# A change to a kernel

A Trainium2 kernel in Tile. Each change is traced through the code before it is run; then its result is given, and at the end why.

## The inputs

The reference program's inputs, by name, type and shape:

~~~text
x: float32 [1, 256, 256, 128]
L0_conv_mask: float32 [1, 256, 256]
L0_conv_ln_w: float32 [128]
L0_conv_ln_b: float32 [128]
L0_conv_w_tri: float32 [128, 4]
L0_conv_w_q: float32 [128, 128]
L0_conv_w_k: float32 [128, 128]
L0_conv_w_v: float32 [128, 128]
L0_conv_w_g: float32 [128, 128]
L0_conv_b_g: float32 [128]
L0_conv_w_o: float32 [128, 128]
L0_conv_b_o: float32 [128]
L1_conv_Wa1: float32 [128, 16]
L1_conv_ba1: float32 [16]
L1_conv_Wa2: float32 [128, 16]
L1_conv_ba2: float32 [16]
L1_conv_Wb1: float32 [128, 16]
L1_conv_bb1: float32 [16]
L1_conv_Wb2: float32 [128, 16]
L1_conv_bb2: float32 [16]
L1_conv_ln2_g: float32 [16]
L1_conv_ln2_b: float32 [16]
L1_conv_Wg: float32 [128, 128]
L1_conv_bg: float32 [128]
L1_conv_Wz: float32 [16, 128]
L1_conv_bz: float32 [128]
L2_conv_ln_in_w: float32 [128]
L2_conv_ln_in_b: float32 [128]
L2_conv_Wga: float32 [128, 128]
L2_conv_bga: float32 [128]
L2_conv_Wla: float32 [128, 128]
L2_conv_bla: float32 [128]
L2_conv_Wgb: float32 [128, 128]
L2_conv_bgb: float32 [128]
L2_conv_Wlb: float32 [128, 128]
L2_conv_blb: float32 [128]
L2_conv_ln_o_w: float32 [128]
L2_conv_ln_o_b: float32 [128]
L2_conv_Wgo: float32 [128, 128]
L2_conv_bgo: float32 [128]
L2_conv_Wlo: float32 [128, 128]
L2_conv_blo: float32 [128]
L3_conv_w1: float32 [1, 9, 128, 1]
L3_conv_b1: float32 [1]
L3_conv_w2: float32 [1, 9, 128, 128]
L3_conv_b2: float32 [128]
~~~

## The kernel

This version passes the check below. Parts that the changes do not touch are left out, as marked.

~~~python
from contextlib import ExitStack
import concourse.bass as bass
import concourse.tile as tile
from concourse import mybir
from concourse.masks import make_identity
from concourse._compat import with_exitstack
F32 = mybir.dt.float32
AF = mybir.ActivationFunctionType
ALU = mybir.AluOpType
AX = mybir.AxisListType
DRAM = bass.MemoryType.DRAM
PSUM = bass.MemoryType.PSUM
P = 128
N = 256
D = 128
T = N * N
SC = 2048
NSC = T // SC
CK = 512
NH = 4
HC = 32
PAD = 1024
EPS = 1e-5
INF = 1e9
TAPS = 9
@with_exitstack
def kernel_body(ctx: ExitStack, tc: tile.TileContext, a: dict, out: bass.AP):
    nc = tc.nc
    x_tok = a["x"].rearrange("b i j d -> (b i j) d")
    out_tok = out.rearrange("b i j d -> (b i j) d")
    dram = ctx.enter_context(tc.tile_pool(name="dram", bufs=1, space=DRAM))
    def rows(name, n):
        return dram.tile([n, T + PAD], F32, name=name)[:, 0:T]
    xT = rows("xT", D)
    triD = dram.tile([5, T], F32, name="triD")
    rsD = dram.tile([1, T], F32, name="rsD")
    mbD = dram.tile([N, N], F32, name="mbD")
    x1T = rows("x1T", D)
    abD = rows("abD", 32)
    znD = rows("znD", 16)
    x2T = rows("x2T", D)
    aD = dram.tile([P, D, 2 * N], F32, name="aD")
    bD = dram.tile([P, D, 2 * N], F32, name="bD")
    vrD = dram.tile([1, T], F32, name="vrD")
    rs2D = dram.tile([1, T], F32, name="rs2D")
    rkD = dram.tile([1, T], F32, name="rkD")
    kD = rows("kD", D)
    x3T = rows("x3T", D)
    NP = N + 8
    SP_ = (N + 2) * NP
# ... lines 51 to 58 stand in the diff
    ones = const.tile([P, P], F32, name="ones")
    nc.gpsimd.memset(ones, 1.0)
    gmat = const.tile([P, 32, 4], F32, name="gmat")
    nc.gpsimd.memset(gmat, 0.25)
    for sign, base in ((1, 0), (-1, 3)):
        nc.gpsimd.affine_select(
            out=gmat, in_=gmat, compare_op=ALU.is_ge, fill=0.0, base=base,
            pattern=[[-4 * sign, 32], [0, 4]], channel_multiplier=sign,
        )
    gmat = gmat.rearrange("p a b -> p (a b)")
    epst = const.tile([P, 1], F32, name="epst")
    nc.vector.memset(epst, EPS)
    def weight(name):
        src = a[name]
        t = const.tile([src.shape[0], src.shape[1]], F32, name=name + "_sb")
        nc.gpsimd.dma_start(t, src)
        return t
    def column(name):
        src = a[name]
        t = const.tile([src.shape[0], 1], F32, name=name + "_sb")
        nc.gpsimd.dma_start(t, src.unsqueeze(1))
        return t
    ln_w, ln_b = column("L0_conv_ln_w"), column("L0_conv_ln_b")
    b_g, b_o = column("L0_conv_b_g"), column("L0_conv_b_o")
    wo = weight("L0_conv_w_o")
    w0 = const.tile([P, 4 * D + NH], F32, name="w0")
    for i, n in enumerate(("q", "k", "v", "g", "tri")):
        nc.gpsimd.dma_start(w0[:, i * D : min((i + 1) * D, 4 * D + NH)], a[f"L0_conv_w_{n}"])
    u1 = const.tile([P, 32], F32, name="u1")
    u2 = const.tile([P, 32], F32, name="u2")
    ub1 = const.tile([P, 1], F32, name="ub1")
    ub2 = const.tile([P, 1], F32, name="ub2")
    for t, b, i in ((u1, ub1, "1"), (u2, ub2, "2")):
        for j, ab in enumerate("ab"):
            nc.gpsimd.dma_start(t[:, 16 * j : 16 * j + 16], a[f"L1_conv_W{ab}{i}"])
            for q in range(4):
                nc.gpsimd.dma_start(
                    b[32 * q + 16 * j : 32 * q + 16 * j + 16, :], a[f"L1_conv_b{ab}{i}"].unsqueeze(1)
                )
    wg1, bg1 = weight("L1_conv_Wg"), column("L1_conv_bg")
    wz0, bz0 = weight("L1_conv_Wz"), column("L1_conv_bz")
    ln2b = column("L1_conv_ln2_b")
    wz4 = const.tile([P, D], F32, name="wz4")
    nc.vector.memset(wz4, 0.0)
    g4 = const.tile([P, 1], F32, name="g4")
    nc.vector.memset(g4, 0.0)
    for q in range(4):
        nc.gpsimd.dma_start(wz4[32 * q : 32 * q + 16, :], a["L1_conv_Wz"])
        nc.gpsimd.dma_start(g4[32 * q : 32 * q + 16, :], a["L1_conv_ln2_g"].unsqueeze(1))
    lniw, lnib = column("L2_conv_ln_in_w"), column("L2_conv_ln_in_b")
    lnow, lnob = column("L2_conv_ln_o_w"), column("L2_conv_ln_o_b")
    W2 = ("ga", "la", "gb", "lb", "go", "lo")
    w2 = const.tile([P, 6, D], F32, name="w2")
    b2w = const.tile([P, 6], F32, name="b2w")
    for i, n in enumerate(W2):
        nc.gpsimd.dma_start(w2[:, i, :], a[f"L2_conv_W{n}"])
        nc.gpsimd.dma_start(b2w[:, i : i + 1], a[f"L2_conv_b{n}"].unsqueeze(1))
    sel = const.tile([P, 32], F32, name="sel")
    nc.vector.tensor_tensor(sel, ident[:, 0:32], ident[:, 32:64], ALU.add)
    nc.vector.tensor_tensor(sel, sel, ident[:, 64:96], ALU.add)
    nc.vector.tensor_tensor(sel, sel, ident[:, 96:128], ALU.add)
    w1 = const.tile([P, 32], F32, name="w1")
    nc.vector.memset(w1, 0.0)
    with nc.allow_non_contiguous_dma(reason="1152 weights"):
        nc.gpsimd.dma_start(w1[:, :TAPS], a["L3_conv_w1"].rearrange("a t c o -> c (a t o)"))
    b1 = const.tile([P, 1], F32, name="b1")
    nc.gpsimd.dma_start(b1, a["L3_conv_b1"].unsqueeze(0).to_broadcast([P, 1]))
# ... lines 126 to 128 left out
    fill = const.tile([TAPS, 2, 8], F32, name="fill")
    nc.vector.memset(fill[:, 0, :], 0.0)
    nc.vector.memset(fill[:, 1, :], -1e30)
    wsum = const.tile([P, TAPS], F32, name="wsum")
    kcol = const.tile([P, 3], F32, name="kcol")
    def store_groups(queue, dst, s, src):
        queue.dma_start(dst[:, s * SC : (s + 1) * SC].rearrange("c (q t) -> q c t", q=4), src)
# ... lines 136 to 139 left out
    def gn_groups(mv, name):
        with tc.tile_pool(name=name + "_ps", bufs=1, space=PSUM) as ps, tc.tile_pool(
# ... lines 142 to 158 left out
    def new_stats(name):
        return stats_pool.tile([P, T // CK, 6], F32, name=name, tag="gn_stats")
# ... lines 161 to 171 left out
    with tc.tile_pool(name="x0", bufs=1) as xres, tc.tile_pool(name="p0", bufs=3) as sb:
        held = {s: xres.tile([P, SC], F32, name=f"x0_{s}") for s in range(RES, NSC)}
        with tc.tile_pool(name="p0ps", bufs=6, space=PSUM) as ps:
            for s in range(NSC):
# ... lines 176 to 180 left out
                for c in range(4):
                    pt = ps.tile([P, P, 4], F32, name="p0_t")
                    for k in range(4):
                        nc.tensor.transpose(pt[:, :, k], xt[:, c, k, :], ident)
# ... lines 185 to 189 left out
        with tc.tile_pool(name="f0", bufs=1) as fsb, tc.tile_pool(name="f0ps", bufs=1, space=PSUM) as ps:
            cen = fsb.tile([P, P], F32, name="f0_c")
            nc.vector.tensor_scalar(cen, ident, -1.0 / D, None, ALU.add)
# ... lines 193 to 196 left out
            for lo, hi in ((0, 4 * D), (4 * D, 4 * D + NH)):
                pc = ps.tile([P, hi - lo], F32, name="f0_pc", tag=f"f0_pc{lo}")
                nc.tensor.matmul(pc, lhsT=cen, rhs=wa[:, lo:hi], start=True, stop=True)
                nc.vector.tensor_copy(w0c[:, lo:hi], pc)
# ... lines 201 to 212 left out
            for lo, hi in ((0, 4), (4, 6)):
                pc = ps.tile([P, (hi - lo) * D], F32, name="f0_pc2", tag=f"f0_pc2{lo}")
                nc.tensor.matmul(
                    pc, lhsT=cen, rhs=wa2[:, lo:hi, :].rearrange("p w d -> p (w d)"), start=True, stop=True
                )
                nc.vector.tensor_copy(w2c_[:, lo:hi, :].rearrange("p w d -> p (w d)"), pc)
# ... lines 219 to 224 left out
            pb2 = ps.tile([P, TAPS + 1], F32, name="f0_ps", tag="f0_pb2")
            nc.tensor.matmul(pb2[:, :TAPS], lhsT=ones, rhs=w1[:, :TAPS], start=True, stop=True)
            nc.vector.tensor_copy(wsum, pb2[:, :TAPS])
            pk = pb2[:, TAPS : TAPS + 1]
            nc.tensor.matmul(pk, lhsT=w2c, rhs=b2, start=True, stop=True)
            nc.vector.tensor_scalar(kcol[:, 0:1], b2, -1.0, None, ALU.mult)
            nc.vector.scalar_tensor_tensor(kcol[:, 1:2], pk, -1.0, b2, ALU.mult, ALU.subtract)
# ... lines 232 to 254 left out
        with tc.tile_pool(name="p1", bufs=2) as wk_sb, tc.tile_pool(
            name="p1ps", bufs=4, space=PSUM
        ) as ps, tc.tile_pool(name="p1pe", bufs=1, space=PSUM) as psE:
# ... lines 258 to 268 left out
            with tc.manual_schedule():
                sums = []
                for i, s in enumerate(order):
# ... lines 272 to 291 left out
                    while len(sums) > (i < NSC - 1):
                        j, sq = sums.pop(0)
# ... lines 294 to 306 left out
            nc.vector.tensor_tensor(var, e2, mean, ALU.subtract)
# ... lines 308 to 315 left out
    rzD = dram.tile([N // 4, 16, N], F32, name="rzD")
# ... lines 317 to 321 left out
    with tc.tile_pool(name="p2c", bufs=1) as cs:
        triT = cs.tile([P, NH, 2, N], F32, name="triT")
        mbT = cs.tile([P, 2, N], F32, name="mbT")
        with tc.tile_pool(name="p2i", bufs=1) as sb, tc.tile_pool(name="p2ips", bufs=2, space=PSUM) as ps:
# ... lines 326 to 338 left out
            for src, dst, h in [(tri[:, h, :, :], triT[:, h, :, :], h) for h in range(NH)] + [(mk, mbT, None)]:
                pt = ps.tile([P, 2, N], F32, name="p2i_t")
                for u in range(2):
                    for t in range(2):
                        nc.tensor.transpose(pt[:, u, t * P : (t + 1) * P], src[:, t, u * P : (u + 1) * P], ident)
# ... lines 344 to 358 left out
        with tc.tile_pool(name="p2", bufs=2) as sb, tc.tile_pool(name="p2e", bufs=6) as eb, tc.tile_pool(
            name="p2S", bufs=2, space=PSUM
        ) as psS, tc.tile_pool(name="p2z", bufs=1, space=PSUM) as psZ, tc.tile_pool(
            name="p2M", bufs=3, space=PSUM
        ) as psM, tc.manual_schedule():
            groups = {}
            rows = {}
            def load(g):
# ... lines 367 to 370 left out
                nc.sync.dma_start(rs, rsD[:, gs].to_broadcast([P, GT]))
# ... lines 372 to 435 left out
            def attend(i0):
# ... lines 437 to 446 left out
                                start=(u == 0), stop=(u == 1),
                            )
                if r0_ == 0:
                    t["z"] = psZ.tile([P, N], F32, name="p2_z")
                for r in (r0_, r0_ + 1):
                    _, es = rows.pop(g * G + r)
                    for h in range(NH):
                        hp = slice(h * HC, (h + 1) * HC)
                        nc.tensor.matmul(
                            t["z"][hp, :], lhsT=hot[:, r, :], rhs=es[:, h, :], start=(r == 0), stop=(r == G - 1)
                        )
            def gate(i0):
                g, r = divmod(i0, G)
                t = groups[g]
                rs_ = slice(r * N, (r + 2) * N)
                nc.vector.scalar_tensor_tensor(
                    t["u"][:, rs_], t["g"][:, rs_], 1.0, t["o"].rearrange("p r n -> p (r n)"), ALU.add, ALU.mult
                )
                if r == 0:
                    return
                rz = sb.tile([P, N], F32, name="p2_rz")
                nc.vector.reciprocal(rz, t["z"])
                for h in range(NH):
                    nc.sync.dma_start(rzD[g, h * G : (h + 1) * G, :], rz[h * HC : h * HC + G, :])
                rb = sb.tile([P, GT], F32, name="p2_rb")
                for h in range(NH):
                    nc.sync.dma_start(
                        rb[h * HC : (h + 1) * HC, :],
                        rzD[g, h * G : (h + 1) * G, :].rearrange("r n -> (r n)").unsqueeze(0).to_broadcast([HC, GT]),
                    )
                t["rb"] = rb
            def divide(g):
                t = groups[g]
                nc.gpsimd.tensor_tensor(t["u"], t["u"], t["rb"], ALU.mult)
            def output(g, c):
                t = groups[g]
                x1 = t["x"][:, c * CK : (c + 1) * CK]
                pd = psM.tile([P, CK], F32, name="p2_mm")
                nc.tensor.matmul(pd, lhsT=woh, rhs=t["u"][:, c * CK : (c + 1) * CK], start=True, stop=True)
                nc.vector.scalar_tensor_tensor(x1, pd, b_o, x1, ALU.add, ALU.add)
            def close(g, c):
                x1 = groups[g]["x"]
                nc.vector.bn_stats(stats1[:, g * 2 + c, :], x1[:, c * CK : (c + 1) * CK])
                if c == 1:
                    nc.sync.dma_start(x1T[:, g * GT : (g + 1) * GT], x1)
                    del groups[g]
            load(0)
            prepare(0)
            tiles(0)
            for c in range(2):
                for what in "qkvg":
                    project(0, what, c)
            load(1)
            prepare(1)
            for j in range(2 * NG + 5):
                g, half = divmod(j, 2)
                now = j < 2 * NG
                back = 0 <= j - 2 < 2 * NG
                nxt = g + 1 if g + 1 < NG else None
                out = (g - 2, 0) if half else (g - 3, 1)
                if not 0 <= out[0] < NG:
                    out = None
                if j == 20:
                    nc.sync.dma_start(
                        sD_tap.rearrange("k (h w) -> k h w", w=NP)[:, :, 0:8],
                        fill[:, 0:1, :].to_broadcast([TAPS, N + 2, 8]),
                    )
                    nc.sync.dma_start(
                        sD_tap[:, 8:NP].rearrange("k (a w) -> k a w", w=8),
# ... lines 516 to 522 stand in the diff
                if half == 1 and g + 2 < NG:
                    load(g + 2)
                if 0 <= 2 * j - 1 < N:
                    weigh(2 * j - 1)
                if now:
                    scores(2 * j)
                    bias(2 * j, 0)
                    bias(2 * j, 1)
                if back:
                    attend(2 * j - 4)
                    gate(2 * j - 4)
                if now:
                    weigh(2 * j)
                    scores(2 * j + 1)
                    bias(2 * j + 1, 0)
                if nxt:
                    project(nxt, "q", half)
                if out:
                    output(*out)
                if now:
                    bias(2 * j + 1, 1)
                if nxt:
                    project(nxt, "k", half)
                    project(nxt, "v", half)
                    project(nxt, "g", half)
                if out:
                    close(*out)
                if half == 0 and 0 <= g - 2 < NG:
                    divide(g - 2)
                if half == 1 and g + 2 < NG:
                    prepare(g + 2)
    flag = const.tile([P, 1], mybir.dt.int32, name="flag")
    with tc.tile_pool(name="chk", bufs=1) as sb, tc.tile_pool(name="chkps", bufs=1, space=PSUM) as ps:
        mv = sb.tile([P, 2], F32, name="chk_mv")
        nc.vector.bn_aggr(mv, stats1.rearrange("p n s -> p (n s)"))
        ok = sb.tile([P, 2], F32, name="chk_ok")
        nc.vector.tensor_scalar(ok, mv, 0.0, 0.0, ALU.mult, ALU.is_equal)
        pn = ps.tile([P, 2], F32, name="chk_n")
        nc.tensor.matmul(pn, lhsT=ones, rhs=ok, start=True, stop=True)
        bad = sb.tile([P, 2], F32, name="chk_bad")
        nc.vector.tensor_scalar(bad, pn, P - 0.5, None, ALU.is_lt)
        nc.vector.tensor_tensor(flag, bad[:, 0:1], bad[:, 1:2], ALU.max)
    again = nc.values_load(flag[0:1, 0:1], min_val=0, max_val=1)
    with tc.If(again > 0):
        general_attention(
            tc, dict(xT=xT, rsD=rsD, mbD=mbD, triD=triD, x1T=x1T),
            dict(wf=wf, wo=wo, b_g=b_g, b_o=b_o, cqkg=cqkg, cv=cv, ctri=ctri, toff=toff, mneg=mneg, ident=ident),
            dram, stats1,
        )
    bz = const.tile([P, 1], F32, name="bz")
    wzc = const.tile([P, D], F32, name="wzc")
    m1, r1 = gn_finish(stats1, "gn1")
    v1 = const.tile([P, 32], F32, name="v1")
    v2 = const.tile([P, 32], F32, name="v2")
    vb1 = const.tile([P, 1], F32, name="vb1")
    vb2 = const.tile([P, 1], F32, name="vb2")
    wgf = const.tile([P, D], F32, name="wgf")
    bgf = const.tile([P, 1], F32, name="bgf")
    with tc.tile_pool(name="f1", bufs=1) as sb, tc.tile_pool(name="f1ps", bufs=1, space=PSUM) as ps:
        for w, wf_, ub, vb, n in ((u1, v1, ub1, vb1, "1"), (u2, v2, ub2, vb2, "2")):
            nc.vector.tensor_scalar(wf_, w, r1, None, ALU.mult)
# ... lines 584 to 586 left out
            nc.vector.tensor_tensor(vb, ub, pb, ALU.subtract)
# ... lines 588 to 590 left out
        nc.vector.tensor_tensor(bgf, bg1, pb, ALU.subtract)
# ... lines 592 to 596 left out
        for q in range(4):
            nc.gpsimd.affine_select(
                out=cen[:, q, :], in_=cen[:, q, :], compare_op=ALU.is_ge, fill=0.0, base=-32 * q,
                pattern=[[0, 32]], channel_multiplier=1,
            )
            nc.gpsimd.affine_select(
                out=cen[:, q, :], in_=cen[:, q, :], compare_op=ALU.is_ge, fill=0.0, base=32 * q + 31,
                pattern=[[0, 32]], channel_multiplier=-1,
            )
        nc.vector.tensor_tensor(cen.rearrange("p q c -> p (q c)"), cen.rearrange("p q c -> p (q c)"), ident, ALU.add)
# ... lines 607 to 612 left out
    with tc.tile_pool(name="x1", bufs=1) as xres, tc.tile_pool(name="xs1", bufs=3) as xsb:
        held = {s: xres.tile([P, SC], F32, name=f"x1_{s}") for s in range(0, NSC, NSC // R1)}
        with tc.tile_pool(name="p3", bufs=3) as sb, tc.tile_pool(name="p3ps", bufs=3, space=PSUM) as ps:
# ... lines 616 to 640 left out
        with tc.tile_pool(name="z", bufs=1) as zb, tc.tile_pool(name="zs", bufs=2) as sb, tc.tile_pool(
            name="zps", bufs=2, space=PSUM
        ) as ps:
# ... lines 644 to 646 left out
            base = zb.tile([P, 2 * N], F32, name="z_base")
            for q in range(4):
                A = sb.tile([P, 4, 2 * N], F32, name="z_A")
# ... lines 650 to 652 left out
                for c in range(4):
                    at = tri_turn(nc, ps, sb, A, c, ident, nc.scalar.copy)
                    pz = tri_multiply(nc, ps, at, B, c).rearrange("p t n -> p (t n)")
                    k = 4 * q + c
                    if k == 0:
                        nc.vector.tensor_copy(base, pz)
                        nc.vector.memset(Z[:, 0, :], 0.0)
                        continue
                    nc.vector.tensor_tensor(Z[:, k, :], pz, base, ALU.subtract)
# ... lines 662 to 676 left out
            for q in range(4):
                zq = Z[:, 4 * q : 4 * q + 4, :]
                nc.vector.tensor_tensor(zq, zq, s1.unsqueeze(1).to_broadcast([P, 4, 2 * N]), ALU.mult)
# ... lines 680 to 683 left out
        with tc.tile_pool(name="p4", bufs=2) as sb, tc.tile_pool(name="p4psg", bufs=2, space=PSUM) as psg, tc.tile_pool(
            name="p4psz", bufs=2, space=PSUM
        ) as psz, tc.manual_schedule():
# ... lines 687 to 703 left out
            for s in range(NSC):
# ... lines 705 to 731 left out
                if len(pending) > 1:
                    finish(*pending.pop(0))
                    if s > 1 and s - 2 not in held:
                        fetch1(*((xsb, "xs", 3) if len(loaded) % 7 < 3 else (sb, "xs2", 4)))
            finish(*pending.pop(0))
# ... lines 737 to 746 left out
    with tc.tile_pool(name="f2", bufs=1) as sb, tc.tile_pool(name="f2ps", bufs=1, space=PSUM) as ps:
# ... lines 748 to 751 left out
    def broadcast_rows(psX, rows, s, name):
        rb = [psX.tile([P, 2, CK], F32, name=name, tag="x") for _ in range(2)]
        for c in range(4):
            nc.tensor.matmul(
                rb[c // 2][:, c % 2, :], lhsT=sel[32 * c : 32 * c + 32, s : s + 1].to_broadcast([32, P]),
# ... lines 757 to 763 left out
    with tc.tile_pool(name="p5", bufs=2) as sb, tc.tile_pool(name="p5psX", bufs=1, space=PSUM) as psX, tc.tile_pool(
        name="p5psM", bufs=3, space=PSUM
    ) as psM, tc.manual_schedule():
# ... lines 767 to 781 left out
        def sums5(b):
            st = psX.tile([P, 2, CK], F32, name="p5_st")
            for j in range(KB):
                s = b * KB + j
                for i, (w, src) in enumerate(((slide2, xs[s]), (slide, sqs[s]))):
                    for c in range(4):
                        nc.tensor.matmul(
                            st[32 * c : 32 * c + 32, i, :], lhsT=w[:, 31 - s : 63 - s],
                            rhs=src[:, c * CK : (c + 1) * CK], start=(j == 0), stop=(j == KB - 1),
# ... lines 791 to 795 left out
            nc.vector.tensor_tensor(var, st[:, 1, :], mean2, ALU.subtract)
# ... lines 797 to 806 left out
        def factor5(b):
            v = vars_.pop(b)
# ... lines 809 to 812 left out
        def spread5(s):
            if s < NSC:
                zns[s] = sb.tile([P, SC], F32, name="p5_zn", bufs=3)
                nc.sync.dma_start(zns[s], rs2D[:, s * SC : (s + 1) * SC].to_broadcast([P, SC]))
        def normalise5(s):
            if s < NSC:
                nc.vector.scalar_tensor_tensor(zns[s], xs[s], m2, zns[s], ALU.subtract, ALU.mult)
# ... lines 820 to 878 left out
    with tc.tile_pool(name="p6", bufs=3) as sb, tc.tile_pool(name="p6s", bufs=1) as ssb, tc.tile_pool(
        name="p6ps", bufs=3, space=PSUM
    ) as ps:
# ... lines 882 to 885 left out
        with tc.manual_schedule():
            quads = {}
            def load6(q):
                if q < D // 4:
                    A = sb.tile([P, 4, 2 * N], F32, name="p6_A")
# ... lines 891 to 894 left out
            def turn6(c):
                return tri_turn(nc, ps, sb, quads[c // 4][0], c % 4, ident, nc.vector.tensor_copy)
            for q in range(3):
                load6(q)
            at = turn6(0)
            for c in range(D):
# ... lines 901 to 904 left out
                pz = tri_multiply(nc, ps, at, quads[q][1], c % 4).rearrange("p t n -> p (t n)")
                at = nxt
# ... lines 907 to 929 left out
    with tc.tile_pool(name="p7", bufs=2) as sb, tc.tile_pool(name="p7psX", bufs=2, space=PSUM) as psX, tc.tile_pool(
        name="p7psM", bufs=2, space=PSUM
    ) as psM, tc.manual_schedule():
# ... lines 933 to 945 left out
                nc.vector.tensor_tensor(kns[s][:, hs], rb[h], ks[s][:, hs], ALU.mult)
            del ks[s]
        def normalise_z(s):
            rb = broadcast_rows(psX, rs2, s, "p7_rz")
            zns[s] = sb.tile([P, SC], F32, name="p7_zn")
            for h in range(2):
                hs = slice(h * H2, (h + 1) * H2)
                nc.vector.scalar_tensor_tensor(zns[s][:, hs], xs[s][:, hs], m2, rb[h], ALU.subtract, ALU.mult)
        def product7(src, w, h):
            pm = psM.tile([P, 2, CK], F32, name="p7_pm")
            for c in range(2):
                k = 2 * h + c
                nc.tensor.matmul(pm[:, c, :], lhsT=w, rhs=src[:, k * CK : (k + 1) * CK], start=True, stop=True)
            return pm.rearrange("p c t -> p (c t)")
        def finish7(s):
            junk = sb.tile([P, SC], F32, name="p7_j", bufs=1)
            nc.scalar.activation(junk, xs[s], AF.Identity, bias=m2neg, accum_out=g1[:, s : s + 1])
            nc.scalar.activation(junk, xs[s], AF.Square, bias=m2neg, accum_out=g2[:, s : s + 1])
            nc.sync.dma_start(x3T[:, s * SC : (s + 1) * SC], xs[s])
            del xs[s]
        for s in range(3):
            load7(s)
        normalise_k(0)
        normalise_z(0)
        for s in range(NSC):
            load7(s + 3)
            gt = sb.tile([P, SC], F32, name="p7_g")
            for h in range(2):
                hs = slice(h * H2, (h + 1) * H2)
                pg = product7(zns[s], wf2[:, 4, :], h)
                nc.scalar.activation(gt[:, hs], pg, AF.Sigmoid, bias=b2w[:, 4:5])
                pl = product7(kns[s], w2c_[:, 5, :], h)
                nc.vector.scalar_tensor_tensor(gt[:, hs], pl, b2w[:, 5:6], gt[:, hs], ALU.add, ALU.mult)
                if s + 1 < NSC:
                    (normalise_k if h else normalise_z)(s + 1)
            nc.gpsimd.tensor_tensor(xs[s], xs[s], gt, ALU.add)
            if s:
                finish7(s - 1)
        finish7(NSC - 1)
    mv3 = const.tile([P, 2], F32, name="mv3")
    d3 = const.tile([P, 2], F32, name="d3")
    nc.vector.tensor_reduce(d3[:, 0:1], g1, AX.X, ALU.add)
    nc.vector.tensor_reduce(d3[:, 1:2], g2, AX.X, ALU.add)
    nc.vector.tensor_scalar(d3, d3, 1.0 / T, None, ALU.mult)
    nc.vector.tensor_tensor(mv3[:, 0:1], d3[:, 0:1], m2, ALU.add)
    nc.vector.tensor_tensor(d3[:, 0:1], d3[:, 0:1], d3[:, 0:1], ALU.mult)
    nc.vector.tensor_tensor(mv3[:, 1:2], d3[:, 1:2], d3[:, 0:1], ALU.subtract)
    m3, r3 = gn_groups(mv3, "gn3")
    rs2_scope.close()
    w1f = const.tile([P, 32], F32, name="w1f")
    nc.vector.tensor_scalar(w1f, w1, r3, None, ALU.mult)
    s0 = const.tile([P, 1], F32, name="s0")
    k0 = const.tile([P, 1], F32, name="k0")
    with tc.tile_pool(name="f3ps", bufs=1, space=PSUM) as ps:
        pb = ps.tile([P, 1], F32, name="f3_s")
        for q in range(4):
            nc.tensor.matmul(pb[32 * q : 32 * q + 32, :], lhsT=w1f, rhs=m3, start=True, stop=True)
        nc.vector.tensor_scalar(s0, pb, -1.0, None, ALU.mult)
        nc.vector.scalar_tensor_tensor(k0, m3, -1.0, r3, ALU.mult, ALU.mult)
    R = 8
    NR = N // R
# ... lines 1007 to 1012 stand in the diff
    ) as psX, tc.manual_schedule():
        x3r = x3T.rearrange("d (h w) -> d h w", w=N)
        xs, zs, pbs, qs, blocks = {}, {}, {}, {}, {}
        ers = [sb.tile([P, CK], F32, name=f"p9_er{i}", bufs=1) for i in range(2)]
        def load9(s):
            if s < NR:
                xs[s] = sb.tile([P, R, N], F32, name="p9_x", bufs=9)
                nc.sync.dma_start(xs[s], x3r[:, s * R : (s + 1) * R, :])
        def taps(x, h0, n):
            pp = psX.tile([P, 2, CK], F32, name="p9_pp", tag="x")
            for c in range(n):
                nc.tensor.matmul(
                    pp[32 * c : 32 * c + 32, 0, :], lhsT=w1f, rhs=x[:, 2 * c : 2 * c + 2, :], start=True, stop=True
                )
            st = sb.tile([P, 2, N], F32, name="p9_st", bufs=3)
            nc.scalar.activation(
                st[0 : 32 * n].rearrange("p h w -> p (h w)"), pp[0 : 32 * n, 0, :], AF.Identity, bias=s0[0 : 32 * n]
            )
            for c in range(n):
                at = 8 + (h0 + 2 * c + 1) * NP
                nc.sync.dma_start(
# ... lines 1034 to 1090 stand in the diff
            def take(lo, hi, src):
                nc.scalar.activation(zs[s][:, lo:hi, :], src, AF.Identity, bias=k0, scale=r3)
            take(0, 1, xs[s - 1][:, R - 1 : R, :] if s else xe[:, 1:2, :])
            if s + 1 < NR:
                take(1, R, xs[s][:, 0 : R - 1, :])
            else:
                take(1, R - 2, xs[s][:, 0 : R - 3, :])
                take(R - 2, R, xs[s][:, R - 2 : R, :])
        def finish_z(s):
            eb = broadcast_rows(psX, ers[s // 2 % 2], s % 2, "p9_eb")
            zf = zs[s].rearrange("p h w -> p (h w)")
            for h in range(2):
                hs = slice(h * H2, (h + 1) * H2)
                nc.vector.tensor_tensor(zf[:, hs], eb[h], zf[:, hs], ALU.add)
        def product9(src, h):
            pm = psM.tile([P, H, N], F32, name="p9_pm")
            for c in range(2):
                r = h * H + 2 * c
                nc.tensor.matmul(
                    pm[:, 2 * c : 2 * c + 2, :], lhsT=w2c, rhs=src[:, r : r + 2, :], start=True, stop=True
                )
            return pm
        def p_half(s, h):
            rows_ = slice(h * H, (h + 1) * H)
            pm = product9(zs[s], h)
            nc.vector.scalar_tensor_tensor(
                pbs[s][:, rows_, 1:N], pm[:, :, 0 : N - 1], kcol[:, 0:1], zs[s][:, rows_, 1:N], ALU.max, ALU.add
            )
        def residual(s):
            q, pb = qs[s], pbs[s]
            nc.gpsimd.tensor_tensor(q[:, :, 1 : N - 2], q[:, :, 1 : N - 2], pb[:, :, 0 : N - 3], ALU.add)
            nc.gpsimd.tensor_tensor(q[:, :, N - 2 : N], q[:, :, N - 2 : N], pb[:, :, N - 2 : N], ALU.add)
            nc.gpsimd.tensor_tensor(q[:, :, 0:1], q[:, :, 0:1], pb[:, :, N - 1 : N], ALU.add)
        def q_half(s, h):
            rows_ = slice(h * H, (h + 1) * H)
            q = qs[s]
            pm = product9(pbs[s], h)
            nc.vector.scalar_tensor_tensor(
                q[:, rows_, 0 : N - 2], pm[:, :, 0 : N - 2], kcol[:, 1:2], q[:, rows_, 0 : N - 2], ALU.max, ALU.add
            )
            nc.vector.scalar_tensor_tensor(
                q[:, rows_, N - 2 : N - 1], pm[:, :, N - 1 : N], kcol[:, 1:2], q[:, rows_, N - 2 : N - 1],
                ALU.max, ALU.add,
            )
        def emit(s):
            qf = qs.pop(s).rearrange("p h w -> p (h w)")
            ot = sb.tile([P, SC // P, D], F32, name="p9_o")
            for h in range(2):
                pt = psX.tile([P, 2 * H, D], F32, name="p9_pt", tag="x")
                for k in range(2 * H):
                    b = h * 2 * H + k
                    nc.tensor.transpose(pt[:, k, :], qf[:, b * P : (b + 1) * P], ident)
                nc.scalar.copy(ot[:, h * 2 * H : (h + 1) * 2 * H, :], pt)
            nc.sync.dma_start(
                out_tok[s * SC : (s + 1) * SC, :].rearrange("(k p) d -> p k d", p=P), ot
            )
        xe = sb.tile([P, 2, N], F32, name="p9_xe", bufs=1)
        nc.sync.dma_start(xe, x3r[:, N - 2 : N, :])
        for s in range(2):
# ... lines 1150 to 1186 stand in the diff
        for s in range(4, LEAD + 1):
            load9(s)
        finish_z(0)
# ... lines 1190 to 1203 stand in the diff
                qs[s] = sb.tile([P, R, N], F32, name="p9_q", bufs=3)
                nc.scalar.activation(qs[s], xs[s], AF.Identity, bias=kcol[:, 2:3])
                if s + 1 < NR:
                    start_z(s + 1)
# ... lines 1208 to 1216 stand in the diff
                q_half(s - 1, 0)
                q_half(s - 1, 1)
                nc.scalar.activation(
                    qs[s - 1][:, :, N - 1 : N], qs[s - 1][:, :, N - 1 : N], AF.Identity, bias=kcol[:, 1:2]
                )
# ... lines 1222 to 1235 stand in the diff
    nc = tc.nc
    G = 4
    GT = G * N
    qscale = 1.0 / float(HC) ** 0.5
    statD = dram.tile([N // G, P, 12], F32, name="statD")
    with tc.tile_pool(name="gac", bufs=1) as cs, tc.tile_pool(name="ga", bufs=1) as sb, tc.tile_pool(
        name="gae", bufs=2
    ) as eb, tc.tile_pool(name="gaS", bufs=2, space=PSUM) as psS, tc.tile_pool(
        name="gaT", bufs=2, space=PSUM
    ) as psT, tc.tile_pool(name="gaM", bufs=2, space=PSUM) as psM:
        tri = cs.tile([P, NH, 2, N], F32, name="ga_tri")
        nc.sync.dma_start(
            tri.rearrange("p h t n -> p (h t) n"),
            d["triD"][:NH, :].rearrange("h (t p n) -> p (h t) n", p=P, n=N),
        )
        rs = cs.tile([P, 2, N], F32, name="ga_rs0")
        nc.sync.dma_start(rs, d["rsD"].rearrange("o (t p n) -> p (o t) n", p=P, n=N))
        for h in range(NH):
            nc.vector.scalar_tensor_tensor(
                tri[:, h, :, :], tri[:, h, :, :], w["toff"][:, h : h + 1], rs, ALU.add, ALU.mult
            )
            nc.vector.tensor_scalar(tri[:, h, :, :], tri[:, h, :, :], w["ctri"][:, h : h + 1], None, ALU.add)
        bg = cs.tile([P, 1], F32, name="ga_bg")
        nc.vector.tensor_add(bg, w["b_g"], w["cqkg"][:, 2:3])
        with tc.For_i(0, N // G) as g:
            gs = bass.ds(g * GT, GT)
            xn = sb.tile([P, GT], F32, name="ga_xn")
            xr = sb.tile([P, GT], F32, name="ga_xr")
            nc.sync.dma_start(xr, d["xT"][:, gs])
            rb = sb.tile([P, GT], F32, name="ga_rb")
            nc.sync.dma_start(rb, d["rsD"][:, gs].to_broadcast([P, GT]))
            nc.vector.scalar_tensor_tensor(xn, xr, w["mneg"], rb, ALU.add, ALU.mult)
            mb = sb.tile([P, G, N], F32, name="ga_mb")
            nc.sync.dma_start(mb, d["mbD"][bass.ds(g * G, G), :].unsqueeze(0).to_broadcast([P, G, N]))
            qT = sb.tile([P, GT], F32, name="ga_q")
            kT = sb.tile([P, GT], F32, name="ga_k")
            gT = sb.tile([P, GT], F32, name="ga_g")
            v = sb.tile([P, GT // P, D], F32, name="ga_v")
            for c in range(GT // CK):
                cs_ = slice(c * CK, (c + 1) * CK)
                for m, dst in ((0, qT), (1, kT), (3, gT)):
                    pm = psM.tile([P, CK], F32, name="ga_mm")
                    nc.tensor.matmul(
                        pm, lhsT=w["wf"][:, m * D : (m + 1) * D], rhs=xn[:, cs_], start=True, stop=True
                    )
                    if m == 0:
                        nc.vector.tensor_scalar(dst[:, cs_], pm, w["cqkg"][:, 0:1], qscale, ALU.add, ALU.mult)
                    elif m == 1:
                        nc.vector.tensor_scalar(dst[:, cs_], pm, w["cqkg"][:, 1:2], None, ALU.add)
                    else:
                        nc.scalar.activation(dst[:, cs_], pm, AF.Sigmoid, bias=bg)
                pm = psM.tile([P, CK], F32, name="ga_mm")
                for k in range(4):
                    b = c * 4 + k
                    nc.tensor.matmul(
                        pm[:, k * D : (k + 1) * D], lhsT=xn[:, b * P : (b + 1) * P], rhs=w["wf"][:, 2 * D : 3 * D],
                        start=True, stop=True,
                    )
                nc.vector.tensor_tensor(
                    v[:, c * 4 : c * 4 + 4, :], pm.rearrange("p (k d) -> p k d", d=D), w["cv"], ALU.add
                )
# ... lines 1297 to 1299 left out
            for r in range(G):
                o = psM.tile([P, N], F32, name="ga_o", tag="ga_mm")
                for h in range(NH):
# ... lines 1303 to 1311 left out
                    nc.vector.tensor_tensor(e, e, mb[:, r, :].unsqueeze(1).to_broadcast([P, 2, N]), ALU.add)
                    nmax = eb.tile([P, 2], F32, name="ga_nmax")
                    nc.vector.tensor_reduce(nmax, e, AX.X, ALU.max, negate=True)
# ... lines 1315 to 1324 left out
                    for u in range(2):
                        for t in range(2):
                            nc.tensor.transpose(
                                pT[:, u, t * P : (t + 1) * P], e[:, t, u * P : (u + 1) * P], w["ident"]
# ... lines 1329 to 1343 left out
            nc.sync.dma_start(
                statD[bass.ds(g, 1), :, :].rearrange("g p s -> p (g s)"), st.rearrange("p c s -> p (c s)")
# ... lines 1346 to 1349 left out
def tri_turn(nc, ps, sb, A, c, ident, evacuate):
    Ac = A[:, c, :].rearrange("p (t k u) -> p t u k", t=2, u=2)
    pa = ps.tile([P, 2, N], F32, name="tp_a")
    for u in range(2):
        for t in range(2):
            nc.tensor.transpose(pa[:, u, t * P : (t + 1) * P], Ac[:, t, u, :], ident)
    at = sb.tile([P, 2, N], F32, name="tp_at")
    evacuate(at, pa)
    return at
def tri_multiply(nc, ps, at, B, c):
    Bc = B[:, c, :].rearrange("p (u n) -> p u n", u=2)
    pz = ps.tile([P, 2, N], F32, name="tp_z")
    for t in range(2):
        for u in range(2):
            nc.tensor.matmul(
                pz[:, t, :], lhsT=at[:, u, t * P : (t + 1) * P], rhs=Bc[:, u, :], start=(u == 0), stop=(u == 1)
# ... lines 1366 to 1399 left out
~~~

## The check

Each version is built for the chip and then run in the instruction-level simulator with its race detector on. The run must end, and the outputs must be finite and agree with the reference within bounds. A version can fail by a data race, a semaphore race, a deadlock, NaN or inf, wrong values, a read of memory that it has not written, or a refusal by the build. The simulator fills memory that was never written with NaN and refuses most reads of bytes that still belong to an earlier tile. Tile gives a tile its slot at its first write; tiles of one tag take their slots in the order in which the code first writes them, while other ready work may be reordered; a deadlock over slots is found when the kernel is built.

## Change 1, to the kernel above

~~~diff
--- before.py
+++ after.py
@@ -51,8 +51,8 @@
     sD = dram.tile([1, TAPS * (SP_ + 1)], F32, name="sD")
     sD_tap = sD[:, 0 : TAPS * SP_].rearrange("o (k t) -> (o k) t", k=TAPS)
     sD_shift = sD.rearrange("o (k t) -> (o k) t", k=TAPS)
-    tD = dram.tile([N + 2, N], F32, name="tD")
-    eD = dram.tile([1, T], F32, name="eD")
+    tD = dram.tile([1, (N + 2) * NP], F32, name="tD")
+    eD = dram.tile([1, N * NP], F32, name="eD")
     const = ctx.enter_context(tc.tile_pool(name="const", bufs=1))
     ident = const.tile([P, P], F32, name="ident")
     make_identity(nc, ident)
@@ -516,7 +516,8 @@
                         fill[:, 1:2, :].to_broadcast([TAPS, N // 8, 8]),
                     )
                     nc.sync.dma_start(
-                        tD[1:2, :].rearrange("o (a w) -> o a w", w=8), fill[0:1, 0:1, :].to_broadcast([1, N // 8, 8])
+                        tD[:, NP : 2 * NP].rearrange("o (a w) -> o a w", w=8),
+                        fill[0:1, 0:1, :].to_broadcast([1, NP // 8, 8]),
                     )
                 if half == 0 and nxt:
                     tiles(nxt)
@@ -1007,6 +1008,7 @@
     H = R // 2
     BR = 16
     NB = N // BR
+    BW = NP // 8
     LEAD = 6
     with tc.tile_pool(name="p9", bufs=2) as sb, tc.tile_pool(name="p9psM", bufs=2, space=PSUM) as psM, tc.tile_pool(
         name="p9psX", bufs=2, space=PSUM
@@ -1034,57 +1036,61 @@
                     sD_tap[:, at : at + 2 * NP].rearrange("k (h w) -> k h w", w=NP)[:, :, 0:N],
                     st[32 * c : 32 * c + TAPS],
                 )
-        def load_taps(St, b, up, lo, hi, width, at):
-            for q in range(8):
-                first = (b * BR + lo - up + 1) * NP + 32 * q + (40 - width) // 2
-                src = sD_shift[:, first : first + (hi - lo) * NP].rearrange("k (h w) -> h k w", w=NP)
-                nc.sync.dma_start(St[BR * q + lo : BR * q + hi, :, at : at + width], src[:, :, 0:width])
+        def load_taps(St, row, up, width, at, lo=0):
+            n = P - lo
+            src = sD_shift[:, 0:BW]
+            first = (row - up + 1) * NP + (BW + 8 - width) // 2
+            nc.sync.dma_start(
+                St[lo:P, :, at : at + width],
+                bass.AP(
+                    tensor=src.tensor, offset=src.offset + first, ap=[[BW, n], [SP_ + 1, TAPS], [1, width]]
+                ),
+            )
         def load_block(b):
-            St = sb.tile([P, TAPS, 72], F32, name="p9_S")
-            load_taps(St, b, 1, 0, BR, 40, 32)
-            load_taps(St, b, 0, 0, BR, 32, 0)
+            St = sb.tile([P, TAPS, 2 * BW + 8], F32, name="p9_S")
+            load_taps(St, b * BR, 1, BW + 8, BW)
+            load_taps(St, b * BR, 0, BW, 0)
             blocks[b] = dict(St=St)
-        def t_rows(h):
-            return tD.rearrange("h (q w) -> q h w", w=32)[:, h + 2 : h + 2 + BR, :]
+        def image_rows(d, row, n=BR):
+            return d[:, row * NP : (row + n) * NP].rearrange("o (p w) -> p (o w)", w=BW)
         def sum_taps(b):
             k = blocks[b]
-            k["acc"] = sb.tile([P, 72], F32, name="p9_acc")
+            k["acc"] = sb.tile([P, 2 * BW + 8], F32, name="p9_acc")
             nc.vector.tensor_reduce(k["acc"], k["St"].rearrange("p k w -> p w k"), AX.X, ALU.add)
-            k["t"] = sb.tile([P, 40], F32, name="p9_t")
-            nc.vector.scalar_tensor_tensor(k["t"], k["acc"][:, 32:72], b1, inside, ALU.add, ALU.mult)
+            k["t"] = sb.tile([P, BW + 8], F32, name="p9_t")
+            nc.vector.scalar_tensor_tensor(k["t"], k["acc"][:, BW:], b1, inside, ALU.add, ALU.mult)
             nc.vector.tensor_scalar(k["t"], k["t"], 0.0, None, ALU.max)
         def keep_t(b):
-            k = blocks[b]
-            nc.sync.dma_start(t_rows(b * BR - 1), k["t"][:, 4:36])
-            k["t2"] = sb.tile([P, 32], F32, name="p9_t2")
-            nc.sync.dma_start(k["t2"], t_rows(b * BR - 2))
+            nc.sync.dma_start(image_rows(tD, b * BR + 1), blocks[b]["t"][:, 4 : 4 + BW])
+        def load_t(b):
+            t2 = blocks[b]["t2"] = sb.tile([P, BW], F32, name="p9_t2")
+            nc.sync.dma_start(t2, image_rows(tD, b * BR))
         def image_u(b):
             k = blocks[b]
-            t = k["t"][:, 0:32]
-            nine = bass.AP(tensor=t.tensor, offset=t.offset, ap=[list(t.ap[0]), [1, 32], [1, TAPS]])
-            prod = sb.tile([P, 32, TAPS], F32, name="p9_prod", bufs=1)
-            nc.vector.tensor_tensor(prod, nine, wsum.unsqueeze(1).to_broadcast([P, 32, TAPS]), ALU.mult)
-            k["u"] = sb.tile([P, 32], F32, name="p9_u")
+            t = k["t"][:, 0:BW]
+            nine = bass.AP(tensor=t.tensor, offset=t.offset, ap=[list(t.ap[0]), [1, BW], [1, TAPS]])
+            prod = sb.tile([P, BW, TAPS], F32, name="p9_prod", bufs=1)
+            nc.vector.tensor_tensor(prod, nine, wsum.unsqueeze(1).to_broadcast([P, BW, TAPS]), ALU.mult)
+            k["u"] = sb.tile([P, BW], F32, name="p9_u")
             nc.vector.tensor_reduce(k["u"], prod, AX.X, ALU.add)
-            nc.vector.tensor_tensor(k["u"], k["u"], k["acc"][:, 0:32], ALU.add)
+            nc.vector.tensor_tensor(k["u"], k["u"], k["acc"][:, 0:BW], ALU.add)
             nc.vector.tensor_scalar(k["u"], k["u"], b1, 0.0, ALU.add, ALU.max)
         def image_e(b):
             k = blocks.pop(b)
-            e = sb.tile([P, 32], F32, name="p9_e")
+            e = sb.tile([P, BW], F32, name="p9_e")
             nc.vector.tensor_tensor(e, k["u"], k["t2"], ALU.add)
-            e_rows = eD.rearrange("o (h q w) -> q (o h) w", q=8, w=32)
             if b < NB - 1:
-                nc.sync.dma_start(e_rows[:, b * BR : (b + 1) * BR, :], e)
+                nc.sync.dma_start(image_rows(eD, b * BR), e)
             else:
-                for q in range(8):
-                    p0 = BR * q
-                    nc.sync.dma_start(e_rows[q, N - BR : N - 2, :], e[p0 : p0 + BR - 2, :])
-                    nc.sync.dma_start(e_rows[q, N - 2 : N - 1, :], e[p0 + BR - 1 : p0 + BR, :])
-                    nc.sync.dma_start(e_rows[q, N - 1 : N, :], k["t"][p0 + BR - 1 : p0 + BR, 4:36])
+                nc.sync.dma_start(image_rows(eD, N - BR, BR - 2), e[0 : P - 16, :])
+                nc.sync.dma_start(image_rows(eD, N - 2, 1), e[P - 8 : P, :])
+                nc.sync.dma_start(image_rows(eD, N - 1, 1), k["t"][P - 8 : P, 4 : 4 + BW])
+        def load_e(b):
+            e_chunks = eD.rearrange("o (s c h w) -> c (o s) h w", c=4, h=2, w=NP)
             for c in range(4):
                 nc.sync.dma_start(
-                    ers[b % 2][32 * c : 32 * c + 2, :],
-                    eD.rearrange("o (s c t) -> c (o s) t", c=4, t=CK)[c, 2 * b : 2 * b + 2, :],
+                    ers[b % 2][32 * c : 32 * c + 2, :].rearrange("s (h w) -> s h w", h=2),
+                    e_chunks[c, 2 * b : 2 * b + 2, :, 0:N],
                 )
         def start_z(s):
             zs[s] = sb.tile([P, R, N], F32, name="p9_z", bufs=3)
@@ -1150,37 +1156,32 @@
             load9(s)
         for er in ers:
             nc.gpsimd.memset(er, 0.0)
-        S0 = sb.tile([P, TAPS, 72], F32, name="p9_S")
+        S0 = sb.tile([P, TAPS, 2 * BW + 8], F32, name="p9_S")
         nc.vector.memset(S0, 0.0)
-        inside = sb.tile([P, 40], F32, name="p9_in", bufs=1)
+        col = sb.tile([P, 1], F32, name="p9_col", bufs=1)
+        inside = sb.tile([P, BW + 8], F32, name="p9_in", bufs=1)
         nc.vector.memset(inside, 1.0)
-        nc.gpsimd.affine_select(
-            out=inside[:, 0:4], in_=inside[:, 0:4], compare_op=ALU.is_ge, fill=0.0, base=-BR,
-            pattern=[[0, 4]], channel_multiplier=1,
-        )
-        nc.gpsimd.affine_select(
-            out=inside[:, 36:40], in_=inside[:, 36:40], compare_op=ALU.is_ge, fill=0.0, base=P - BR - 1,
-            pattern=[[0, 4]], channel_multiplier=-1,
-        )
+        nc.vector.tensor_reduce(col, ident.rearrange("p (r q) -> p q r", q=8)[:, 0, :], AX.X, ALU.add)
+        nc.vector.tensor_scalar(inside[:, 0:4], inside[:, 0:4], col, None, ALU.subtract)
+        nc.vector.tensor_reduce(col, ident.rearrange("p (r q) -> p q r", q=8)[:, 7, :], AX.X, ALU.add)
+        nc.vector.tensor_scalar(inside[:, 29:], inside[:, 29:], col, None, ALU.subtract)
         taps(xe, N - 2, 1)
         for s in range(2):
             taps(xs[s], s * R, 4)
         start_z(0)
-        load_taps(S0, NB - 1, 1, BR - 1, BR, 40, 32)
+        load_taps(S0, N - 1, 1, BW + 8, BW, P - 8)
         blocks[-1] = dict(St=S0)
         load_block(0)
         for s in range(2, 4):
             load9(s)
         sum_taps(-1)
-        t254 = blocks.pop(-1)["t"]
-        for q in range(8):
-            nc.sync.dma_start(
-                tD[0:1, 32 * q : 32 * q + 32], t254[BR * q + BR - 1 : BR * q + BR, 4:36]
-            )
+        nc.sync.dma_start(image_rows(tD, 0, 1), blocks.pop(-1)["t"][P - 8 : P, 4 : 4 + BW])
         sum_taps(0)
         keep_t(0)
+        load_t(0)
         image_u(0)
         image_e(0)
+        load_e(0)
         for s in range(2, 4):
             taps(xs[s], s * R, 4)
         load_block(1)
@@ -1190,14 +1191,20 @@
         sum_taps(1)
         keep_t(1)
         image_u(1)
+        load_t(1)
         image_e(1)
         for s in range(4, LEAD):
             taps(xs[s], s * R, 4)
+        load_e(1)
         load_block(2)
         load9(LEAD + 1)
         for s in range(NR + 2):
             load9(s + 8)
             b = s // 2 + 2
+            if s % 2 == 1 and b < NB:
+                load_t(b)
+            if s % 2 == 0 and 2 < b <= NB:
+                load_e(b - 1)
             if s < NR:
                 pbs[s] = sb.tile([P, R, N], F32, name="p9_pb")
                 nc.scalar.activation(pbs[s][:, :, 0:1], zs[s][:, :, 0:1], AF.Identity, bias=kcol[:, 0:1])
@@ -1208,9 +1215,6 @@
                 p_half(s, 0)
                 p_half(s, 1)
                 del xs[s]
-            if s % 2 == 0 and b < NB:
-                sum_taps(b)
-                keep_t(b)
             if s + 1 < NR:
                 finish_z(s + 1)
             if 0 < s <= NR:
@@ -1222,14 +1226,17 @@
                 del pbs[s - 1], zs[s - 1]
             if s < NR:
                 residual(s)
+            if b < NB:
+                if s % 2 == 0:
+                    sum_taps(b)
+                    keep_t(b)
+                    image_u(b)
+                else:
+                    image_e(b)
             if s + LEAD < NR:
                 taps(xs[s + LEAD], (s + LEAD) * R, 4)
-            if s % 2 == 0 and b < NB:
-                image_u(b)
-            if s % 2 == 1 and b < NB:
-                image_e(b)
-                if b + 1 < NB:
-                    load_block(b + 1)
+            if s % 2 == 1 and b + 1 < NB:
+                load_block(b + 1)
             if s > 1:
                 emit(s - 2)
 def general_attention(tc, d, w, dram, stats1):
~~~

### Trace

1. Inventory, in diff order.
- `tD` and `eD` take row pitch NP, as flat rows of 258*264 and 256*264.
- The `tD` fill now zeroes flat 264..527, which is tD row 1.
- `BW` = 264/8 = 33.
- `load_taps` becomes one DMA with AP `[[BW, n], [SP_ + 1, TAPS], [1, width]]`; `p9_S` goes from [128,9,72] to [128,9,74].
- `image_rows` replaces `t_rows`; `load_t` splits off `keep_t`, and `load_e` off `image_e`.
- `p9_acc`, `p9_t`, `p9_t2`, `p9_prod`, `p9_u` and `p9_e` change width.
- The start section rebuilds `inside` through `col` and loads `S0` rows 120..127.
- The main loop moves `load_t`, `load_e`, `sum_taps`, `keep_t`, `image_u` and `image_e`.

2. Geometry. Sixteen rows of 264 are 4224 = 128*33, so partition p = 8r+q holds flat positions 264r+33q onward. Image column x is stored at column 8+x, so t index i means x = 33q+i-4. For q = 7 the columns beyond 255 start at i = 29, which is the start in `inside[:, 29:]`. For q = 0, i = 0..3 is x < 0. `col` sums ident over p%8 == 0, then over p%8 == 7, and is subtracted from ones, which gives zeros there. Each `col` value is written before its use. The mask is right.

3. Are the `tD` rows written before they are read? `keep_t(b)` writes rows 16b+1..16b+16 and `load_t(b)` reads 16b..16b+15. For b = 0, row 0 comes from `image_rows(tD, 0, 1)` with t rows 120..127, and rows 1..15 from `keep_t(0)`. For b = 1, row 16 comes from `keep_t(0)`. For b = 15, the last row written is 256, inside 258. The pad columns get masked zeros. In the loop `load_t(2)` at s=1 follows `keep_t(2)` at s=0. This closes.

4. `eD` and `ers`. `image_e(2)` runs at s=1 and `load_e(2)` at s=2 into `ers[0]`; its first user is `finish_z(4)`, issued at s=3. The previous user of `ers[0]`, `finish_z(1)`, is issued at s=0. At the end `image_e(15)` is at s=27 and `load_e(15)` at s=28, before `finish_z(30)` at s=29. The last block writes e[0:112] to rows 240..253, e[120:128] to row 254 and t[120:128] to row 255, so rows 240..255 are covered. `load_e` takes only columns 0:N. This holds too.

5. Slots. `p9_S` has two: S0, block 0, then block 1, whose load comes after `sum_taps(-1)`. `p9_t2` has two and `load_t(1)` follows `load_t(0)`; `load_t(2)` follows the use of block 0 in `image_e(0)`. `nine` reaches 32+8 = 40 inside a width of 41. Growth is 72 bytes per S tile. No cycle appears.

6. Which sD cells does `load_taps` now read? The address of tap k is k*(SP_+1) + first + 33p + w, so within tap k's image it is flat first+33p+w+k. Take `load_taps(St, b * BR, 0, BW, 0)` with b = 0: first = 1*264 + (41-33)//2 = 268. At p = 127 that is 268+4191 = 4459 = 16*264+235. With w up to 32 and k up to 8 the top is 16*264+275, which is padded row 17, column 11.

The removed form with q = 7 started at 224+4 and ended at 228+31+8 = 267, column 3 of row 17. That lay inside the eight pad columns, which the fill `[:, :, 0:8]` covers for all N+2 rows. The new form also enters data columns 8..11 wherever w+k is at least 37: k = 5..8, w = 29..32.

7. Has anything written row 17, columns 8..11, before `load_block(0)`? `taps` stores at `8 + (h0 + 2 * c + 1) * NP`, so image row h goes to padded row h+1. Before `load_block(0)` the calls are `taps(xe, N - 2, 1)`, rows 255 and 256, and `taps(xs[s], s * R, 4)` for s = 0, 1, rows 1..16. The fills cover columns 0..7 of every row and columns 8.. of row 0 only. Padded row 17 data comes from `taps(xs[2], 16, 4)`, issued after `load_e(0)`. The printed order therefore leaves these cells unwritten.

8. Is that only a first-trip matter? `load_block(1)` reaches row 33 after taps for s = 2, 3, which end at row 32. `load_block(2)` reaches row 49 with rows through 48 written. In the loop at s=1, `load_block(3)` reaches row 65 after `taps(xs[7], 56, 4)`, which ends at row 64. For b = 15 the reach is row 257, columns 8..11, which no printed line writes at all, although it lies inside the buffer (rows 0..257). At a middle block the cells are one strip short as well, and `load_block` precedes the later store, so later stores cannot help the read.

9. The other load, up=1 with width 41: first = 16b*264, at p = 127 the top is 16b*264+4191+40+8, row 16b+16, column 15. For b = 0 row 16 is written by taps of s=1. S0: first = 255*264, top is row 256, column 15, written by the `xe` taps. These are sound.

10. Where does the unwritten strip go? `tensor_reduce(k["acc"], ...)` over St takes acc[127, 29..32] from NaN. `image_u` adds acc[:, 0:BW] into u, then `image_e` stores e at eD row 15, columns 260..263. `load_e` omits those, and t uses only acc[:, BW:], so the image outputs are not reached. `inside` masks t only, not u. The read still happens, first in the DMA of `load_block(0)` and then in the vector reduce, and the stated check refuses reads of memory not written.

11. Is there an ordering danger beside it? The later `taps` store of row 17 overlaps an earlier read of the same tile; Tile tracks access history on `sD`, and the new AP carries `src.tensor`, so the store waits. Nothing points to a race.

12. Forecast. Masks, row windows, ers rotation and slots hold. The certain fault is the right overhang of the up=0 load: four columns past the pads, in a row that the taps have not stored yet, on every block and every schedule. It should be met as a read of never-written memory at `load_block(0)`. The remaining doubt is that the values stay in discarded columns, so a checker looking only at the outputs would miss it.

Verdict before the run: it reads memory that it has not written, or goes out of bounds (chance of passing: 27 in 100).

### Result

The version produced NaN or inf.

~~~text
NonfiniteError: sD_72 has 10 nan elements, 0.026304713804713803%
~~~

## Trying a fix

Step 6 found it. The percentage implies 38016 elements, or 128 * TAPS * BW: the width-33 read of `sD`. Its cells at p = 127 with w + k >= 37 number 1 + 2 + 3 + 4 = 10. The repair must initialise every block's overhang, row 257 included.

~~~diff
--- before.py
+++ after.py
@@ -513,4 +513,8 @@
                     )
                     nc.sync.dma_start(
+                        sD_tap.rearrange("k (h w) -> k h w", w=NP)[:, 1 : N + 2, 8:16],
+                        fill[:, 0:1, :].to_broadcast([TAPS, N + 1, 8]),
+                    )
+                    nc.sync.dma_start(
                         sD_tap[:, 8:NP].rearrange("k (a w) -> k a w", w=8),
                         fill[:, 1:2, :].to_broadcast([TAPS, N // 8, 8]),
~~~

Zeros in columns 8..15 of rows 1..257 cover columns 8..11 of row 16b+17 for every block. Row 0 keeps its -1e30, and `taps` later replaces the image cells, ordered by Tile's tracking of `sD`. The zeros reach only columns of `eD` that `load_e` omits. No SBUF is added. The new DMA has the form of the neighbouring fill; the chief risk is a later fault in the moved block schedule that this stop concealed. Chance of passing: 84 in 100.

The patched version passed the check.

The run confirms that with columns 8..15 of rows 1..257 filled the check meets no NaN, and that no second fault shows; the patched version was not run on a chip. The patch cures the fault and keeps the whole change. It costs one more DMA, wider than needed: the only cells that a load names before any store are columns 8..11 of rows 16b+17.

## Why change 1 failed

The rule comes from the task's check: memory that was never written holds NaN, so every cell that a load names must have been written before it, even where its value is later discarded.

Before the change the unshifted load was 32 wide and its last piece ended at column 3 of the next row, inside the pads that the fill covers in all N+2 rows.

By the code, a chip would not be harmed: the strip reaches only `eD` columns 260..263, which `load_e` skips (not run).

The trace in hindsight. Steps 6 and 7 decided it, and both hold: one takes the unshifted load past the pads, the other finds no earlier store there. The read of unwritten memory that step 12 expected was reported as NaN in `sD`. The result settles step 12's doubt: the checker does object, although step 10's path shows the values end in discarded columns. The message gives no block, so "every block" in step 12 rests on the arithmetic of step 8, and that arithmetic is why the fill in the patched version runs down to row 257. The pass of the patched version agrees with steps 2 to 5, 9 and 11, which found masks, row windows, `ers` rotation, slots and ordering sound.

To carry over. When several small loads of a padded image become one access pattern, compute the last address of the last partition with the tap shift added, and check that every cell the pattern names up to it lies in a filled pad or has already been stored, even for columns discarded later.
